# A change to a kernel

A Trainium2 kernel in Tile. Each change is traced through the code before it is run; then its result is given, and at the end why.

## The inputs

The reference program's inputs, by name, type and shape:

~~~text
x: float32 [1, 128, 256]
ctx_768: float32 [1, 12544, 192]
L0_xattn_Wq: float32 [256, 256]
L0_xattn_bq: float32 [256]
L0_xattn_Wk: float32 [192, 256]
L0_xattn_bk: float32 [256]
L0_xattn_Wv: float32 [192, 256]
L0_xattn_bv: float32 [256]
L0_xattn_W1: float32 [256, 512]
L0_xattn_b1: float32 [512]
L0_xattn_W2: float32 [512, 256]
L0_xattn_b2: float32 [256]
L0_attn_c_attn_w: float32 [256, 768]
L0_attn_c_attn_b: float32 [768]
L0_attn_c_proj_w: float32 [256, 256]
L0_attn_c_proj_b: float32 [256]
L0_ffn_Wg: float32 [256, 8]
L0_ffn_bg: float32 [8]
L0_ffn_W1: float32 [8, 256, 1024]
L0_ffn_b1: float32 [8, 1024]
L0_ffn_W2: float32 [8, 1024, 256]
L0_ffn_b2: float32 [8, 256]
L1_xattn_Wq: float32 [256, 1024]
L1_xattn_Wk: float32 [192, 1024]
L1_xattn_Wv: float32 [192, 1024]
L1_xattn_Wo: float32 [1024, 256]
L1_xattn_bo: float32 [256]
L1_attn_W: float32 [256, 256]
L1_ffn_router_kernel_DE: float32 [256, 8]
L1_ffn_kernel_gating_EDF: float32 [8, 256, 512]
L1_ffn_kernel_up_EDF: float32 [8, 256, 512]
L1_ffn_kernel_down_EFD: float32 [8, 512, 256]
~~~

## The kernel

This version passes the check below. Parts that the changes do not touch are left out, as marked.

~~~python
from contextlib import ExitStack, contextmanager
import concourse.bass as bass
import concourse.tile as tile
from concourse import mybir
from concourse.masks import make_identity
from concourse._compat import with_exitstack
F32 = mybir.dt.float32
AF = mybir.ActivationFunctionType
ALU = mybir.AluOpType
AX = mybir.AxisListType
P = 128
D = 256
C = 192
SK = 12544
NH = 16
NE = 8
KB = 512
SB = 1024
RING = 28
EPS = 1e-5
ROW_BV, ROW_XB2, ROW_AV, ROW_PROJ, ROW_BO, ROW_BG = 0, 256, 512, 768, 1024, 1280
ROWS = 1288
COL_BQ, COL_BK, COL_XB1, COL_AQK, COL_B1 = 0, 2, 4, 8, 12
COLS = 76
@with_exitstack
def perceiver(ctx: ExitStack, tc: tile.TileContext, a: dict, out: bass.AP):
    nc = tc.nc
    const = ctx.enter_context(tc.tile_pool(name="const", bufs=1))
    ring = ctx.enter_context(tc.tile_pool(name="ring", bufs=RING))
    xp = ctx.enter_context(tc.tile_pool(name="xp", bufs=2))
    small = ctx.enter_context(tc.tile_pool(name="small", bufs=4))
    banks = {}
    @contextmanager
    def psum_pool(name, w):
        with tc.tile_pool(name=name, bufs=2, space=bass.MemoryType.PSUM) as pool:
            banks["pool"], banks["w"] = pool, w
            yield pool
    def ps_s(name):
        return banks["pool"].tile([P, 2, KB], F32, tag="s", name=name)
    def ps_w(name):
        return banks["pool"].tile([P, KB], F32, tag="w", name=name, bufs=banks["w"])
    def slot(name):
        return ring.tile([P, 2 * KB], F32, tag="p", name=name)
    def slot_weight(name, ap):
        k, n = ap.shape
        t = slot(name)[:, : (k // P) * n].rearrange("p (c n) -> p c n", n=n)
        nc.sync.dma_start(t, ap.rearrange("(c p) n -> p c n", p=P))
        return t
    ps_wide, ps_t, ps_mm = ps_s, ps_w, ps_w
    def weight(pool, name, ap, tag=None):
        k, n = ap.shape
        t = pool.tile([P, k // P, n], F32, tag=tag or name, name=name)
        nc.sync.dma_start(t, ap.rearrange("(c p) n -> p c n", p=P))
        return t
    def context_weight(pool, name, ap):
        n = ap.shape[1]
        lo = pool.tile([P, n], F32, tag=name + "_lo", name=name + "_lo")
        hi = pool.tile([P, n], F32, tag=name + "_hi", name=name + "_hi")
        nc.sync.dma_start(lo, ap[0:P, :])
        nc.sync.dma_start(hi[0:64, :], ap[P:C, :])
        nc.sync.dma_start(hi[64:P, :], ap[P:C, :])
        return lo, hi
    ident = const.tile([P, P], F32, name="ident")
    make_identity(nc, ident)
    ones = const.tile([P, P], F32, name="ones")
    nc.gpsimd.memset(ones, 1.0)
    headmask = const.tile([P, 8], F32, name="headmask")
# ... lines 68 to 76 left out
    parity = const.tile([P, 2], F32, name="parity")
# ... lines 78 to 81 left out
    causal = const.tile([P, P], F32, name="causal")
# ... lines 83 to 87 left out
    rank = const.tile([P, NE], F32, name="rank")
    for e in range(NE):
        nc.gpsimd.memset(rank[:, e : e + 1], float(NE - e))
    eps = const.tile([P, 1], F32, name="eps")
    nc.gpsimd.memset(eps, EPS)
    rows = const.tile([1, ROWS], F32, name="rows")
    cols = const.tile([P, COLS], F32, name="cols")
    def add_row(ps, off, n, start=False, rows=rows):
        nc.tensor.matmul(ps, ones[0:1, :], rows[0:1, off : off + n], start=start, stop=True)
    def layernorm(x, name, bank=None):
        stats = small.tile([P, nc.vector.BN_STATS_DIM], F32, tag="bnst", name=name + "_st")
        nc.vector.bn_stats(stats, x)
        mv = small.tile([P, nc.vector.BN_AGGR_DIM], F32, tag="bnmv", name=name + "_mv")
        nc.vector.bn_aggr(mv, stats)
        std = small.tile([P, 1], F32, tag="std", name=name + "_std")
        nc.scalar.activation(std, mv[:, 1:2], AF.Sqrt, bias=eps)
        rstd = small.tile([P, 1], F32, tag="rstd", name=name + "_rstd")
        nc.vector.reciprocal(rstd, std)
        xn = xp.tile([P, D], F32, tag="xn", name=name)
        nc.vector.tensor_scalar(xn, x, mv[:, 0:1], rstd, ALU.subtract, ALU.mult)
        return xn, transposed(xp, xn, 2, name + "T", tag="xnT", bank=bank)
    def transposed(pool, t, n, name, tag, bank=None, **kw):
        tT = pool.tile([P, n, P], F32, tag=tag, name=name, **kw)
        for g in range(0, n, 4):
            m = min(4, n - g)
            pt = ps_t(f"{name}_ps{g}") if bank is None else bank
            for i in range(m):
                nc.tensor.transpose(pt[:, i * P : (i + 1) * P], t[:, (g + i) * P : (g + i + 1) * P], ident)
            nc.vector.tensor_copy(tT[:, g : g + m, :].rearrange("p c n -> p (c n)"), pt[:, : m * P])
        return tT
    def residual(x, ps, name):
        y = xp.tile([P, D], F32, tag="x", name=name)
        nc.vector.tensor_tensor(y, ps, x, ALU.add)
        return y
    def block_diagonal(pool, qT, chunk, qbd):
        nc.vector.tensor_tensor(
            qbd[:, 8 * chunk : 8 * chunk + 8, :],
            qT.unsqueeze(1).to_broadcast([P, 8, P]),
            headmask.unsqueeze(2).to_broadcast([P, 8, P]),
            ALU.mult,
        )
    def normalised(pool, acc, hd, name):
        rden = small.tile([P, NH], F32, tag="rden", name=name + "_rden")
        nc.vector.reciprocal(rden, acc[:, :, hd])
        o = pool.tile([P, NH, hd], F32, tag="o", name=name)
        nc.vector.tensor_tensor(
            o, acc[:, :, 0:hd], rden.unsqueeze(2).to_broadcast([P, NH, hd]), ALU.mult
        )
        return o.rearrange("p h d -> p (h d)")
    NS = (SK + SB - 1) // SB
    def load_context(pool, name, s, bufs, queue=None):
# ... lines 139 to 141 left out
        lo = pool.tile([P, SB], F32, tag="ctx_lo", name=name + "_lo", bufs=bufs)
        hi = pool.tile([P, SB // 2], F32, tag="ctx_hi", name=name + "_hi", bufs=bufs)
        queue = queue or nc.sync
        queue.dma_start(lo[:, :n], a["ctxT"][0:P, k0 : k0 + n])
        for r in range(2):
            queue.dma_start(
                hi[64 * r : 64 * r + 64, :h], a["ctxT"][P:C, k0 + r * h : k0 + (r + 1) * h]
            )
        return lo, hi, h
    def project_keys(name, wk, cx, j, bank=None):
        lo, hi, h = cx
        ps = [(bank or ps_w)(f"{name}_{r}") for r in range(2)]
        js = slice(j * P, (j + 1) * P)
        def tiled():
            for r in range(2):
                rs = slice(64 * r, 64 * r + 64)
                nc.tensor.matmul(ps[r][:, :h], wk[1][rs, js], hi[rs, :h], start=True, stop=False)
        def whole(r):
            nc.tensor.matmul(ps[r][:, :h], wk[0][:, js], lo[:, r * h : (r + 1) * h], start=False, stop=True)
        return ps, tiled, whole
    def project_values(name, wv, cx, j, bank=None):
        lo, hi, h = cx
        ps = [(bank or ps_w)(f"{name}_{r}") for r in range(2)]
        js = slice(j * P, (j + 1) * P)
        def tiled():
            for kc in range(h // P):
                ks = slice(kc * P, (kc + 1) * P)
                for r in range(2):
                    rs = slice(64 * r, 64 * r + 64)
                    nc.tensor.matmul(
                        ps[r][:, ks], hi[rs, ks], wv[1][rs, js], start=(kc == 0), stop=False,
                        skip_group_check=True,
                    )
        def whole(r):
            for kc in range(h // P):
                nc.tensor.matmul(
                    ps[r][:, kc * P : (kc + 1) * P], lo[:, r * h + kc * P : r * h + (kc + 1) * P],
                    wv[0][:, js], start=False, stop=True, skip_group_check=True,
                )
        return ps, tiled, whole
    def turned(pt, src):
        m = src.shape[1]
        for i in range(m):
            nc.tensor.transpose(pt[:, i * P : (i + 1) * P], src[:, i, :], ident)
        return pt[:, : m * P].rearrange("p (m q) -> p m q", q=P)
    def spread_column(dst, col):
        nc.tensor.transpose(dst, col.to_broadcast([P, P]), ident)
    def evacuated(i, dst, src):
        if i:
            nc.scalar.copy(dst, src)
        else:
            nc.vector.tensor_copy(dst, src)
    def router(logits, name):
        nmax = small.tile([P, 1], F32, tag="r_nmax", name=name + "_nmax")
        nc.vector.tensor_reduce(nmax, logits, AX.X, ALU.max, negate=True)
        pr = small.tile([P, NE], F32, tag="r_e", name=name + "_e")
        nc.scalar.activation(pr, logits, AF.Exp, bias=nmax)
        tot = small.tile([P, 1], F32, tag="r_tot", name=name + "_tot")
        nc.vector.tensor_reduce(tot, pr, AX.X, ALU.add)
        rtot = small.tile([P, 1], F32, tag="r_rtot", name=name + "_rtot")
        nc.vector.reciprocal(rtot, tot)
        prob = small.tile([P, NE], F32, tag="r_p", name=name + "_p")
        nc.vector.tensor_scalar(prob, pr, rtot, None, ALU.mult)
        best = []
        for i in range(2):
            m = small.tile([P, 1], F32, tag=f"r_m{i}", name=f"{name}_m{i}")
            nc.vector.tensor_reduce(m, prob, AX.X, ALU.max)
            at = small.tile([P, NE], F32, tag=f"r_at{i}", name=f"{name}_at{i}")
            nc.vector.scalar_tensor_tensor(at, prob, m, rank, ALU.is_equal, ALU.mult)
            first = small.tile([P, 1], F32, tag=f"r_first{i}", name=f"{name}_first{i}")
            nc.vector.tensor_reduce(first, at, AX.X, ALU.max)
            oh = small.tile([P, NE], F32, tag=f"r_oh{i}", name=f"{name}_oh{i}")
            nc.vector.tensor_scalar(oh, at, first, None, ALU.is_equal)
            best.append((m, oh))
            if i == 0:
                rest = small.tile([P, NE], F32, tag="r_rest", name=name + "_rest")
                nc.vector.scalar_tensor_tensor(rest, oh, -2.0, prob, ALU.mult, ALU.add)
                prob = rest
        return best
    def combined(best, ws, scale, name):
        w = small.tile([P, NE], F32, tag="r_w", name=name + "_w")
        nc.vector.tensor_scalar(w, best[0][1], ws[0], None, ALU.mult)
        w2 = small.tile([P, NE], F32, tag="r_w2", name=name + "_w2")
        nc.vector.scalar_tensor_tensor(w2, best[1][1], ws[1], w, ALU.mult, ALU.add)
        w3 = small.tile([P, NE], F32, tag="r_w3", name=name + "_w3")
        nc.vector.tensor_scalar(w3, w2, scale, None, ALU.mult)
        return w3
    with tc.tile_pool(name="l0w", bufs=1) as lw:
        x = xp.tile([P, D], F32, tag="x", name="x0")
        nc.sync.dma_start(x, a["x"][0])
        xwk = context_weight(lw, "xwk", a["L0_xattn_Wk"])
        nc.sync.dma_start(cols, a["cols"])
        xwq = slot_weight("xwq", a["L0_xattn_Wq"])
        xwv = context_weight(lw, "xwv", a["L0_xattn_Wv"])
        with tc.tile_pool(name="l0x", bufs=1) as work, ExitStack() as ps0:
            pp = ps0.enter_context(psum_pool("ps0", 2))
            AHEAD, LAG = 4, 13
            NV = 5
            sbs = [(j, s) for j in range(2) for s in range(NS)]
            groups = [(m, g) for m, (j, s) in enumerate(sbs) for g in range(min(SB, SK - s * SB) // 256)]
            per_octet = len(groups) // 2
            first = [t % per_octet % 10 == 0 for t in range(len(groups))]
            last = [t + 1 == len(groups) or first[t + 1] for t in range(len(groups))]
            range_of, start_of = [], []
            for t in range(len(groups)):
                if first[t]:
                    start_of.append(t)
                range_of.append(len(start_of) - 1)
            last_of = [t for t in range(len(groups)) if last[t]]
            kTs, ps, mx, spreads, kept, os, deferred = {}, {}, {}, {}, {}, {}, {}
            vs = [work.tile([P, 8, 152], F32, name=f"x0_v{i}") for i in range(NV)]
            for v in vs:
                nc.gpsimd.memset(v[:, :, 0:136].rearrange("p k (h d) -> p k h d", d=17)[:, :, :, 16:17], 1.0)
                nc.gpsimd.memset(v[:, :, 136:152], 1.0)
            NR = len(start_of)
            accs = work.tile([P, NR, 8, 17], F32, name="x0_accs")
            negmax = work.tile([P, NR, 8], F32, name="x0_negmax")
            ctxs = {}
            qz = work.tile([P, 2, 2, P], F32, name="x0_qz")
            def queries(j, xnT, pq):
                for c in range(2):
                    nc.tensor.matmul(
                        pq[:, :P], xwq[:, c, j * P : (j + 1) * P], xnT[:, c, :], start=(c == 0), stop=(c == 1)
                    )
                qT = work.tile([P, P], F32, tag="qT", name=f"x0_qT{j}")
                nc.vector.tensor_scalar(
                    qT, pq[:, :P], cols[:, COL_BQ + j : COL_BQ + j + 1], 0.25, ALU.add, ALU.mult
                )
                for u in range(2):
                    nc.vector.tensor_scalar(qz[:, j, u, :], qT, parity[:, u : u + 1], None, ALU.mult)
            def bank_m(name):
                return pp.tile([P, KB], F32, tag="m", name=name, bufs=1)
            def bank_o(name):
                return pp.tile([P, KB], F32, tag="o", name=name, bufs=1)
            def spare(name):
                return bank_o(name) if name.endswith("_1") else bank_m(name)
            def behind(t):
                return ((1, 2), (3, 4), (5, 6), (7,))[t] if t < 4 else (t + AHEAD,)
            def pieces(t):
                if t >= len(groups):
                    return []
                m, g = groups[t]
                j, s = sbs[m]
                if g == 0:
                    ctxs[m] = load_context(work, f"x0_ctx{m}", s, 2, None if m else nc.scalar)
                    kTs[m] = work.tile([P, SB], F32, tag="kT", name=f"x0_kT{m}", bufs=3)
                lo, hi, h = ctxs[m]
                v = vs[m % NV]
                bias = cols[:, COL_BK + j : COL_BK + j + 1]
                work_of = {"k": ([], [], []), "v": ([], [], [])}
                filling = t < LAG - 1 + AHEAD
                def keys_out(r, src):
                    dst = kTs[m][:, r * h : (r + 1) * h]
                    if filling:
                        nc.scalar.activation(dst, src[:, :h], AF.Identity, bias=bias)
                    else:
                        nc.vector.tensor_scalar(dst, src[:, :h], bias, None, ALU.add)
                def values_out(r, src):
                    n = h // P
                    dst = v[:, r * n : (r + 1) * n, 0:136].rearrange("p k (h d) -> p k h d", d=17)[:, :, :, 0:16]
                    evacuated(filling, dst, src[:, :h].rearrange("p (k h d) -> p k h d", h=8, d=16))
                def first_half(kind, make, w, evacuate):
                    bank = spare if kind == "v" and m < 2 else None
                    unit = make(f"x0_{kind}{m}", w, ctxs[m], j, bank)
                    tiled, whole, out = work_of[kind]
                    tiled.append(unit[1])
                    whole.append(lambda: unit[2](0))
                    out.append(lambda: evacuate(0, unit[0][0]))
                    deferred[m, kind] = lambda: unit[2](1), lambda: evacuate(1, unit[0][1])
                def second_half(kind):
                    for part, f in zip(work_of[kind][1:], deferred.pop((m, kind))):
                        part.append(f)
                short = s == NS - 1
                if g == 0:
                    first_half("k", project_keys, xwk, keys_out)
                if g == 1 or short:
                    second_half("k")
                if g == 2 or short:
                    first_half("v", project_values, xwv, values_out)
                if g == 3 or short:
                    second_half("v")
                return [f for kind in "kv" for part in work_of[kind] for f in part]
            def scores(t):
                m, g = groups[t]
                st = [ps_s(f"x0_s{t}_{k}") for k in range(2)]
                for c in range(2):
                    ks = slice((2 * g + c) * P, (2 * g + c + 1) * P)
                    for i in range(4):
                        rs = slice(32 * i, 32 * i + 32)
                        nc.tensor.matmul(
                            st[i // 2][:, i % 2, 256 * c : 256 * c + 256], kTs[m][rs, ks],
                            qz[rs, sbs[m][0]].rearrange("p u q -> p (u q)"), start=True, stop=True,
                        )
                return st
            def keep(t, st):
                b = range_of[t]
                ps[t] = [slot(f"x0_p{t}_{k}") for k in range(2)]
                if t == start_of[b] + 1:
                    mx[b] = work.tile([P, 2, 2, KB], F32, tag="mx", name=f"x0_mx{b}")
                for k in range(2):
# ... lines 342 to 346 left out
                    if b:
                        nc.vector.tensor_tensor(m, st[1 - k], old, ALU.max)
                if b == 0 and not first[t]:
                    for k in range(2):
                        m = mx[b][:, k]
                        new, old = (ps[i][k].rearrange("p (a n) -> p a n", a=2) for i in (t, t - 1))
                        nc.vector.tensor_tensor(m, new, old if t == 1 else m, ALU.max)
            def fold(b):
                spreads[b] = work.tile([P, 4, 256], F32, tag="spread", name=f"x0_spread{b}", bufs=2)
                for k in (1, 0):
                    dst, m = spreads[b][:, 2 * k : 2 * k + 2], mx[b][:, k].rearrange("p a (c n) -> p a c n", c=2)
                    if last_of[b] - start_of[b] < 9:
                        nc.vector.tensor_reduce(dst, m.rearrange("p a c n -> p a n c"), AX.X, ALU.max)
                    else:
                        nc.vector.tensor_tensor(dst, m[:, :, 0], m[:, :, 1], ALU.max)
            def range_maximum(b):
                for k in (1, 0):
                    free = last_of[b] + 1 - LAG + 2 >= start_of[b] - 1
                    pt = bank_m(f"x0_mt{b}_1") if k and free else ps_w(f"x0_mt{b}_{k}")
                    for a in range(2):
                        for u in range(2):
                            n0 = (2 * a + u) * P
                            nc.tensor.transpose(pt[:, n0 : n0 + P], spreads[b][:, 2 * k + a, u * P : (u + 1) * P], ident)
                    nc.vector.tensor_reduce(
                        negmax[:, b].rearrange("p (u i) -> p i u", u=2)[:, 2 * k : 2 * k + 2],
                        pt.rearrange("p (a u q) -> p a u q", a=2, u=2), AX.X, ALU.max, negate=True,
                    )
            def range_spread(b):
                pbs = [x.rearrange("p (a n) -> p a n", a=2) for x in (ps_w(f"x0_mb{b}"), bank_m(f"x0_m{b}"))]
                kept[b] = pbs
                for k in range(2):
                    for i in range(2):
                        for u in range(2):
                            h = 4 * u + 2 * k + i
                            spread_column(pbs[k][:, i, u * P : (u + 1) * P], negmax[:, b, h : h + 1])
                return pbs
            def range_spread_out(b, pbs):
                for k in range(2):
                    n = 2 - k
                    nc.scalar.copy(spreads[b][:, 2 * k : 2 * k + n], pbs[k][:, :n])
            def shares(t):
                if range_of[t] == NR - 1:
                    return 1, 0
                return (2, 1) if t + LAG - 1 < len(groups) else (2, 0)
            def shift(engine, t, k, banks, by):
                if banks.stop > banks.start:
                    v = ps[t][k].rearrange("p (a c n) -> p a c n", a=2, c=2)[:, banks]
                    n = banks.stop - banks.start
                    engine.tensor_tensor(v, v, by[:, banks].unsqueeze(2).to_broadcast([P, n, 2, 256]), ALU.add)
            def shifted_gpsimd(t):
                for k in range(2):
                    shift(nc.gpsimd, t, k, slice(0, shares(t)[k]), spreads[range_of[t]][:, 2 * k :])
            def shifted_vector(t):
                for k in range(2):
                    shift(nc.vector, t, k, slice(shares(t)[k], 2), kept[range_of[t]][k])
            def exponent(t, k):
                nc.scalar.activation(ps[t][k], ps[t][k], AF.Exp)
            def attend(t):
                m, g = groups[t]
                b = range_of[t]
                if first[t]:
                    os[b] = bank_o(f"x0_o{b}")
                p = ps.pop(t)
                v = vs[m % NV]
                for c in range(2):
                    for u in range(2):
                        for i in range(4):
                            n0 = KB * (i % 2) + 256 * c + P * u
                            nc.tensor.matmul(
                                os[b][32 * i : 32 * i + 32, u * P : (u + 1) * P],
                                v[:, 2 * g + c, 17 * (2 * i + u) : 17 * (2 * i + u) + 32],
                                p[i // 2][:, n0 : n0 + P],
                                start=(first[t] and c == 0 and u == 0), stop=(last[t] and c == 1),
                                skip_group_check=True,
                            )
            def collected(b):
                oT = work.tile([P, 2, P], F32, tag="oT", name=f"x0_oT{b}", bufs=1)
                nc.vector.tensor_copy(oT.rearrange("p u q -> p (u q)"), os.pop(b)[:, 0:256])
                return oT
            def gather(b, oT):
                pt = turned(ps_w(f"x0_ot{b}"), oT)
                nc.vector.tensor_copy(
                    accs[:, b].rearrange("p (u i) d -> p u i d", u=2),
                    pt.rearrange("p u (i d) -> p u i d", i=4)[:, :, :, 0:17],
                )
            with tc.manual_schedule():
                for f in pieces(0):
                    f()
                early = ps_s("x0_early")
                _, xnT = layernorm(x, "ln0", early[:, 0])
                queries(0, xnT, early[:, 1])
                oTs = {}
                spread_at = {max(l + 2, l0 + LAG - 2): b for b, (l0, l) in enumerate(zip(start_of, last_of))}
                for t in range(len(groups) + LAG + 1):
                    e, o = t - LAG + 1, t - LAG
                    e = e if 0 <= e < len(groups) else None
                    o = o if 0 <= o < len(groups) else None
                    st = scores(t) if t < len(groups) else None
                    ended = range_of[t - 1] if 1 <= t < len(groups) + 1 and last[t - 1] else None
                    b = spread_at.get(t)
                    spread = range_spread(b) if b is not None else None
                    if e is not None:
                        shifted_gpsimd(e)
                        if first[e]:
# ... lines 451 to 453 left out
                    if spread:
                        range_spread_out(b, spread)
                    if e is not None:
                        for k in range(2):
                            exponent(e, k)
                    if ended is not None:
                        fold(ended)
                    if 0 <= t - LAG + 2 < len(groups) and not first[t - LAG + 2]:
                        shifted_vector(t - LAG + 2)
                    ahead = [f for n in behind(t) for f in pieces(n)]
                    same = False
                    if o is not None and ahead:
                        (m, g), (mo, go) = groups[t + AHEAD], groups[o]
                        short = sbs[m][1] == NS - 1
                        same = m % NV == mo % NV and (short or g == 3 or (g == 2 and go < 2))
                    for f in () if same else ahead:
                        f()
                    if o is not None:
                        attend(o)
                        if last[o]:
                            oTs[range_of[o]] = collected(range_of[o])
                    for f in ahead if same else ():
                        f()
                    if ended is not None:
                        range_maximum(ended)
                    if t == 5:
                        queries(1, xnT, bank_m("x0_pq1"))
                    elif t == 8:
                        nc.sync.dma_start(rows, a["rows"])
                    if t > LAG and last[t - LAG - 1]:
                        g = range_of[t - LAG - 1]
                        gather(g, oTs.pop(g))
            ps0.close()
            ctx.enter_context(psum_pool("ps1", 4))
            with tc.manual_schedule():
                xw1 = slot_weight("xw1", a["L0_xattn_W1"])
                xw2 = slot_weight("xw2", a["L0_xattn_W2"])
                pb = ps_mm("bvb_ps")
                add_row(pb[:, :D], ROW_BV, D, start=True)
                kw = slot("k0_wk_lo"), slot("k0_wk_hi")
                nc.sync.dma_start(kw[0], a["L1_xattn_Wk"][0:P, :])
# ... lines 495 to 497 left out
                def load_pair(n):
                    hi = slot(f"k0_hi{n}")
                    for s in range(n, min(n + 2, NS)):
                        k0, h = s * SB, min(SB, SK - s * SB) // 2
                        lo = slot(f"k0_lo{s}")
                        nc.sync.dma_start(lo[:, : 2 * h], a["ctxT"][0:P, k0 : k0 + 2 * h])
                        hs = hi[:, (s - n) * KB : (s - n) * KB + h]
                        for r in range(2):
                            nc.sync.dma_start(
                                hs[64 * r : 64 * r + 64, :], a["ctxT"][P:C, k0 + r * h : k0 + (r + 1) * h]
                            )
                        pairs[s] = lo, hs, h
                def first_keys():
                    out = None
                    for s in range(NS):
                        if out:
                            out()
                        h = pairs[s][2]
                        pk, tiled, whole = project_keys(f"k0_{s}", kw, pairs[s], 0)
                        firstk[s] = slot(f"k0_{s}")
                        tiled()
                        yield
                        whole(0)
                        yield
                        whole(1)
                        def out(s=s, h=h, pk=pk):
                            for r in range(2):
                                nc.scalar.copy(firstk[s][:, r * h : (r + 1) * h], pk[r][:, :h])
# ... lines 526 to 528 left out
                def fill(n):
                    for i in range(n):
                        next(steps, None)
# ... lines 532 to 540 left out
                allneg = small.tile([P, 2, 8], F32, tag="allneg", name="x0_allneg")
# ... lines 542 to 556 left out
                for j in range(2):
                    rden = small.tile([P, 8], F32, tag="rden", name=f"x0_rden{j}")
# ... lines 559 to 578 left out
                for f in range(4):
                    nc.vector.tensor_scalar(
                        hT[:, f, :], ph[:, f * P : (f + 1) * P], cols[:, COL_XB1 + f : COL_XB1 + f + 1], 0.0,
                        ALU.add, ALU.max,
                    )
                fill(1)
                py = ps_mm("x0_py")
                for f in range(4):
                    nc.tensor.matmul(py[:, :D], hT[:, f, :], xw2[:, f, :], start=(f == 0), stop=False)
                add_row(py[:, :D], ROW_XB2, D)
                x = residual(x, py[:, :D], "x1")
                fill(3)
                _, xnT = layernorm(x, "ln1")
        def expert_weights(e):
            return (
                [slot_weight(f"f0_w1_{e}_{c}", a["L0_ffn_W1"][e, c * P : (c + 1) * P]) for c in range(2)],
                [slot_weight(f"f0_w2_{e}_{c}", a["L0_ffn_W2"][e, c * 512 : (c + 1) * 512]) for c in range(2)],
            )
        experts = {}
        with tc.tile_pool(name="l0a", bufs=1) as work, tc.manual_schedule():
# ... lines 599 to 601 left out
            qbd = work.tile([P, NH, P], F32, tag="qbd", name="a0_qbd")
            kT = work.tile([P, 2, P], F32, name="a0_kT")
            for j in (0, 2, 1, 3):
# ... lines 605 to 610 left out
                if j < 2:
                    qT = work.tile([P, P], F32, tag="qT", name=f"a0_qT{j}", bufs=2)
# ... lines 613 to 617 left out
            for c in range(2):
                nc.tensor.matmul(pv[:, :D], xnT[:, c, :], caw[c][:, 0, 2 * D : 3 * D], start=(c == 0), stop=False)
            add_row(pv[:, :D], ROW_AV, D)
            v = work.tile([P, NH, 17], F32, name="a0_v")
            nc.gpsimd.memset(v[:, :, 16:17], 1.0)
            acc = work.tile([P, NH, 17], F32, name="a0_acc")
            ps = []
            for g in range(2):
                st = ps_wide(f"a0_s{g}").rearrange("p a (b n) -> p (a b) n", n=P)
                for e in range(8):
                    nc.tensor.matmul(st[:, e, :], qbd[:, 8 * g + e, :], kT[:, g, :], start=True, stop=True)
                sm = work.tile([P, 8, P], F32, tag="sm", name=f"a0_sm{g}", bufs=2)
                nc.vector.tensor_tensor(sm, st, causal.unsqueeze(1).to_broadcast([P, 8, P]), ALU.add)
                nmax = small.tile([P, 8], F32, tag="a_nmax", name=f"a0_nmax{g}")
                nc.vector.tensor_reduce(nmax, sm, AX.X, ALU.max, negate=True)
                p = work.tile([P, 8, P], F32, tag="ap", name=f"a0_p{g}", bufs=2)
                for e in range(8):
                    nc.scalar.activation(p[:, e], sm[:, e], AF.Exp, bias=nmax[:, e : e + 1])
                ps.append(p)
            nc.vector.tensor_copy(v[:, :, 0:16], pv[:, :D].rearrange("p (h d) -> p h d", d=16))
            fill(3)
            load_pair(8)
            for g in range(2):
# ... lines 641 to 645 left out
                for e in range(8):
                    nc.tensor.matmul(
                        av[:, e * 17 : (e + 1) * 17], pT[:, e, :], v[:, 8 * g + e, :], start=True, stop=True
                    )
                nc.vector.tensor_copy(
# ... lines 651 to 658 left out
            for c in range(2):
                nc.tensor.matmul(py[:, :D], oT[:, c, :], cpw[:, c, :], start=(c == 0), stop=False)
            add_row(py[:, :D], ROW_PROJ, D)
            x = residual(x, py[:, :D], "x2")
            fill(4)
    lw = ctx.enter_context(tc.tile_pool(name="l1w", bufs=1))
# ... lines 665 to 667 left out
    b2 = lw.tile([NE, D], F32, name="f0_b2")
    nc.sync.dma_start(b2, a["L0_ffn_b2"])
    with tc.tile_pool(name="l0f", bufs=2) as work, tc.manual_schedule():
# ... lines 671 to 674 left out
        for c in range(2):
            nc.tensor.matmul(pl[:, :NE], xnT[:, c, :], wg[:, c, :], start=(c == 0), stop=False)
        add_row(pl[:, :NE], ROW_BG, NE)
        def up(e):
            w1 = experts[e][0]
            st = ps_wide(f"f0_h{e}").rearrange("p a (b n) -> p (a b) n", n=P)
            for f in range(8):
                for c in range(2):
                    nc.tensor.matmul(
                        st[:, f, :], w1[c][:, 0, f * P : (f + 1) * P], xnT[:, c, :], start=(c == 0), stop=(c == 1)
                    )
            return st
        def between(e, st):
            hb = work.tile([P, 8, P], F32, tag="hb", name=f"f0_hb{e}")
            b1 = cols[:, COL_B1 + 8 * e : COL_B1 + 8 * e + 8]
            nc.vector.tensor_tensor(hb, st, b1.unsqueeze(2).to_broadcast([P, 8, P]), ALU.add)
            hT = work.tile([P, 8, P], F32, tag="hT", name=f"f0_hT{e}")
            nc.scalar.activation(hT, hb, AF.Gelu_apprx_tanh)
            return hT
        def down(e, hT):
            w2 = experts[e][1]
            py = ps_mm(f"f0_py{e}")
            for f in range(8):
                nc.tensor.matmul(py[:, :D], hT[:, f, :], w2[f // 4][:, f % 4, :], start=(f == 0), stop=(f == 7))
            return py
        st = up(0)
        best = router(pl[:, :NE], "f0")
        den = small.tile([P, 1], F32, tag="den", name="f0_den")
        nc.vector.tensor_scalar(den, best[0][0], best[1][0], 1e-6, ALU.add, ALU.add)
        rden = small.tile([P, 1], F32, tag="rden1", name="f0_rden")
# ... lines 705 to 707 left out
        for e in range(NE):
# ... lines 709 to 711 left out
            if e == 0:
                pt = ps_t("f0_weT_ps")
                nc.tensor.transpose(pt[0:NE, 0:P], we, ident)
                weT = lw.tile([NE, P], F32, name="f0_weT")
                nc.vector.tensor_copy(weT, pt[0:NE, 0:P])
            py = down(e, hT)
            if e == 0:
                pb = ps_mm("f0_pb")
                nc.tensor.matmul(pb[:, :D], weT, b2, start=True, stop=True)
                x = residual(x, pb[:, :D], "x3_b")
            if e + 3 < NE:
# ... lines 723 to 726 left out
            y = xp.tile([P, D], F32, tag="x", name=f"x3_{e}")
# ... lines 728 to 730 left out
    with tc.tile_pool(name="l1x", bufs=1) as work:
        ywk = context_weight(work, "ywk", a["L1_xattn_Wk"])
        ywv = context_weight(work, "ywv", a["L1_xattn_Wv"])
        PASSES, LAG = NH // 2, NS + 1
        periods = [(j, s) for j in range(PASSES) for s in range(NS)]
        NP = len(periods)
        ctxs, kTs, vs, ps, mx, sums, spreads, os = {}, {}, {}, {}, {}, {}, {}, {}
        folded, negm = {}, {}
        qT = work.tile([P, 8, P], F32, name="x1_qT")
# ... lines 740 to 744 left out
            def queries(j0, j1):
                pq = ps_mm(f"x1_pq{j0}")
                for j in range(j0, j1):
                    for c in range(2):
                        nc.tensor.matmul(
                            pq[:, (j - j0) * P : (j - j0 + 1) * P], ywq[c][:, 0, j * P : (j + 1) * P],
                            xnT[:, c, :], start=(c == 0), stop=(c == 1),
                        )
                nc.vector.tensor_scalar(
                    qT[:, j0:j1, :].rearrange("p j n -> p (j n)"), pq[:, : (j1 - j0) * P], 0.125, None, ALU.mult
                )
            queries(0, 1)
        oT = work.tile([P, 8, P], F32, name="x1_oT")
        def tiles_of(s):
            n = min(SB, SK - s * SB) // P
            return [(0, 4), (4, 4)] if n == 8 else [(0, n)]
        def context(t):
            ctxs[t] = load_context(work, f"x1_ctx{t}", (t + 1) % NS, 2)
        def keys(t):
            j, s = periods[t]
            kTs[t] = work.tile([P, SB], F32, tag="kT", name=f"x1_kT{t}", bufs=2)
            cx = ctxs[t - 1]
            h = cx[2]
            pk, tiled, whole = project_keys(f"x1_k{t}", ywk, cx, j)
            def out(r):
                dst = kTs[t][:, r * h : (r + 1) * h]
                if r:
                    nc.scalar.copy(dst, pk[r][:, :h])
                else:
                    nc.vector.tensor_copy(dst, pk[r][:, :h])
            return tiled, whole, out
        def values(t):
            j, s = periods[t]
            vs[t] = work.tile([P, 8, P], F32, tag="v", name=f"x1_v{t}", bufs=3)
            cx = ctxs[t + LAG - 2]
            n = cx[2] // P
            pv, tiled, whole = project_values(f"x1_v{t}", ywv, cx, j)
            def out(r):
                nc.scalar.copy(
                    vs[t][:, r * n : (r + 1) * n, :].rearrange("p k d -> p (k d)"), pv[r][:, : n * P]
                )
            return tiled, whole, out
        def scores(t):
            j, s = periods[t]
            sts = []
            for i, (c0, n) in enumerate(tiles_of(s)):
                st = ps_s(f"x1_s{t}_{i}")
                for c in range(n):
                    ks = slice((c0 + c) * P, (c0 + c + 1) * P)
                    for u in range(2):
                        rs = slice(64 * u, 64 * u + 64)
                        nc.tensor.matmul(
                            st[:, u, c * P : (c + 1) * P], kTs[t][rs, ks], qT[rs, j, :], start=True, stop=True
                        )
                sts.append(st[:, :, : n * P])
            return sts
        def scores_kept(p, n):
            return p.rearrange("p (a n) -> p a n", a=2)[:, :, : n * P]
        def keep(t, sts, between=None):
            j, s = periods[t]
            ps[t] = [slot(f"x1_p{t}_{i}") for i in range(len(sts))]
            if s == 0:
                mx[j] = work.tile([P, 2, KB], F32, tag="mx", name=f"x1_mx{j}")
            def copy(i):
                nc.scalar.copy(scores_kept(ps[t][i], sts[i].shape[2] // P), sts[i])
            def maximum(i):
                n = sts[i].shape[2] // P
                if s == 0 and i == 0:
                    return
                old = scores_kept(ps[t][0], 4) if s == 0 else mx[j][:, :, : n * P]
                nc.vector.tensor_tensor(mx[j][:, :, : n * P], sts[i], old, ALU.max)
            if j == 0:
                for i in range(len(sts)):
                    copy(i)
                for i in range(len(sts)):
                    if s or i:
                        n = sts[i].shape[2] // P
                        m = mx[j][:, :, : n * P]
                        old = scores_kept(ps[t][0], 4) if s == 0 else m
                        nc.vector.tensor_tensor(m, scores_kept(ps[t][i], n), old, ALU.max)
                return
            copy(0)
            if between is not None:
                between()
            if len(sts) == 2:
# ... lines 830 to 832 left out
        def fold(j):
            folded[j] = work.tile([P, 2, P], F32, tag="folded", name=f"x1_folded{j}")
            nc.vector.tensor_reduce(folded[j], mx[j].rearrange("p a (c q) -> p a q c", q=P), AX.X, ALU.max)
        def pass_maximum(j):
            pt = turned(ps_w(f"x1_mt{j}"), folded[j])
            negm[j] = small.tile([P, 2], F32, tag="negm", name=f"x1_negm{j}")
            nc.vector.tensor_reduce(negm[j], pt, AX.X, ALU.max, negate=True)
        def pass_spread(j):
            spreads[j] = work.tile([P, 2, P], F32, tag="spread", name=f"x1_spread{j}", bufs=2)
            pb = ps_w(f"x1_mb{j}")
            for u in range(2):
                spread_column(pb[:, u * P : (u + 1) * P], negm[j][:, u : u + 1])
            nc.scalar.copy(spreads[j].rearrange("p u q -> p (u q)"), pb[:, : 2 * P])
        def shifted(t):
            j, s = periods[t]
            for p, (c0, n) in zip(ps[t], tiles_of(s)):
                v = p.rearrange("p (a c q) -> p a c q", a=2, q=P)[:, :, :n, :]
                engine = nc.gpsimd if j < PASSES - 1 else nc.vector
                engine.tensor_tensor(
                    v, v, spreads[j].unsqueeze(2).to_broadcast([P, 2, n, P]), ALU.add
                )
        def exponents(t):
            j, s = periods[t]
            for p, (c0, n) in zip(ps[t], tiles_of(s)):
                v = scores_kept(p, n)
                nc.scalar.activation(v, v, AF.Exp)
        def attend(t):
            j, s = periods[t]
            o = ps_w(f"x1_o{t}")
            total = sum(n for c0, n in tiles_of(s))
            for p, (c0, n) in zip(ps[t], tiles_of(s)):
                for c in range(n):
                    for u in range(2):
                        us = slice(64 * u, 64 * u + 64)
                        n0 = KB * u + c * P
                        nc.tensor.matmul(
                            o[us, 0:P], vs[t][:, c0 + c, us], p[:, n0 : n0 + P], start=(c0 + c == 0),
                            stop=(c0 + c == total - 1), skip_group_check=True,
                        )
            return o
        def added(t, i):
# ... lines 874 to 878 left out
            if j == PASSES - 1:
                if s == 0 and i == 0:
                    sums[j] = work.tile([P, 2, KB], F32, tag="wide", name=f"x1_sums{t}")
# ... lines 882 to 887 left out
            part = work.tile([P, 2, P], F32, tag="part", name=f"x1_part{t}_{i}", bufs=3)
            nc.vector.tensor_reduce(part, v, AX.X, ALU.add)
            if s == 0 and i == 0:
                sums[j] = part
                return
            total = work.tile([P, 2, P], F32, tag="sums", name=f"x1_sums{t}_{i}", bufs=2)
            nc.gpsimd.tensor_tensor(total, sums[j], part, ALU.add)
            sums[j] = total
        def attended(t, o):
            j, s = periods[t]
            if s == 0:
                os[j] = work.tile([P, P], F32, tag="o", name=f"x1_oacc{j}", bufs=2)
                nc.vector.tensor_copy(os[j], o[:, 0:P])
            else:
                nc.vector.tensor_tensor(os[j], o[:, 0:P], os[j], ALU.add)
        def pass_end(j):
            pd = ps_w(f"x1_den{j}")
            n = sums[j].shape[2] // P
            for c in range(n):
                for u in range(2):
                    nc.tensor.matmul(
                        pd[64 * u : 64 * u + 64, 0:P], ones[:, 0:64], sums[j][:, u, c * P : (c + 1) * P],
                        start=(c == 0), stop=(c == n - 1), skip_group_check=True,
                    )
            nc.vector.reciprocal(pd[:, 0:P], pd[:, 0:P])
            nc.vector.tensor_tensor(oT[:, j, :], os[j], pd[:, 0:P], ALU.mult)
# ... lines 914 to 949 left out
                def evicted():
                    k[2](1)
                    for r in range(2):
                        v[2](r)
# ... lines 954 to 985 left out
        py = ps_mm("x1_py")
# ... lines 987 to 990 left out
    with tc.tile_pool(name="l1a", bufs=1) as work:
# ... lines 992 to 995 left out
        wsum = work.tile([P, D], F32, name="a1_wsum")
        nc.scalar.copy(wsum, pc[:, :D])
        ps = ps_mm("a1_ps")
        for c in range(2):
            nc.tensor.matmul(ps[:, :P], xnT[:, c, :], xnT[:, c, :], start=(c == 0), stop=(c == 1))
        nmax = small.tile([P, 1], F32, tag="s_nmax", name="a1_nmax")
        nc.vector.tensor_reduce(nmax, ps[:, :P], AX.X, ALU.max, negate=True)
        nb = small.tile([P, 1], F32, tag="s_nb", name="a1_nb")
        nc.vector.tensor_scalar(nb, nmax, 1.0 / 16.0, None, ALU.mult)
        ex = work.tile([P, P], F32, name="a1_e")
        nc.scalar.activation(ex, ps[:, :P], AF.Exp, bias=nb, scale=1.0 / 16.0)
        tot = small.tile([P, 1], F32, tag="s_tot", name="a1_tot")
        nc.vector.tensor_reduce(tot, ex, AX.X, ALU.add)
        rtot = small.tile([P, 1], F32, tag="s_rtot", name="a1_rtot")
        nc.vector.reciprocal(rtot, tot)
        pr = work.tile([P, P], F32, name="a1_p")
        nc.vector.tensor_scalar(pr, ex, rtot, None, ALU.mult)
        vac = work.tile([P, P], F32, name="a1_vac")
        nc.vector.scalar_tensor_tensor(vac, pr, 0.01, pr, ALU.is_lt, ALU.mult)
        vs = small.tile([P, 1], F32, tag="s_vs", name="a1_vs")
        nc.vector.tensor_reduce(vs, vac, AX.X, ALU.add)
        sp = work.tile([P, P], F32, name="a1_sp")
        nc.vector.tensor_tensor(sp, pr, vac, ALU.subtract)
        ss = small.tile([P, 1], F32, tag="s_ss", name="a1_ss")
        nc.vector.tensor_reduce(ss, sp, AX.X, ALU.add)
        ss1 = small.tile([P, 1], F32, tag="s_ss1", name="a1_ss1")
        nc.vector.tensor_scalar(ss1, ss, 1e-9, None, ALU.add)
        rs = small.tile([P, 1], F32, tag="s_rs", name="a1_rs")
        nc.vector.reciprocal(rs, ss1)
        spn = work.tile([P, P], F32, name="a1_spn")
# ... lines 1026 to 1030 left out
        vs1 = small.tile([P, 1], F32, tag="s_vs1", name="a1_vs1")
        nc.vector.tensor_scalar(vs1, vs, 0.01, None, ALU.mult)
        y = xp.tile([P, D], F32, tag="x", name="x5")
        nc.vector.scalar_tensor_tensor(y, wsum, vs1, x, ALU.mult, ALU.add)
        x = y
    with tc.tile_pool(name="l1f", bufs=2) as work:
# ... lines 1037 to 1041 left out
        dif = small.tile([P, 1], F32, tag="dif", name="f1_dif")
        nc.vector.tensor_tensor(dif, best[1][0], best[0][0], ALU.subtract)
        e2 = small.tile([P, 1], F32, tag="e2", name="f1_e2")
        nc.scalar.activation(e2, dif, AF.Exp)
        den = small.tile([P, 1], F32, tag="den", name="f1_den")
        nc.vector.tensor_scalar(den, e2, 1.0, None, ALU.add)
        rden = small.tile([P, 1], F32, tag="rden1", name="f1_rden")
        nc.vector.reciprocal(rden, den)
        we = combined(best, (1.0, e2), rden, "f1")
        for e in range(NE):
# ... lines 1052 to 1061 left out
            act = work.tile([P, 512], F32, tag="act", name=f"f1_act{e}")
            nc.scalar.activation(act, st[:, 0, :], AF.Silu)
            fuse = work.tile([P, 4, P], F32, tag="fuse", name=f"f1_fuse{e}")
# ... lines 1065 to 1068 left out
            y = xp.tile([P, D], F32, tag="x", name=f"x6_{e}")
# ... lines 1070 to 1072 left out
_AS_GIVEN = [
# ... lines 1074 to 1078 left out
def kernel(**inputs):
# ... lines 1080 to 1103 left out
    for name, v in lay.items():
        v = np.ascontiguousarray(v)
        arrays[f"in_{name}_dram"] = v
        aps[name] = nc.dram_tensor(
            f"in_{name}_dram", v.shape, mybir.dt.from_np(v.dtype), kind="ExternalInput"
        ).ap()
    out = nc.dram_tensor("out_0_dram", (1, P, D), F32, kind="ExternalOutput").ap()
# ... lines 1111 to 1115 left out
~~~

## The check

Each version is built for the chip and then run in the instruction-level simulator with its race detector on. The run must end, and the outputs must be finite and agree with the reference within bounds. A version can fail by a data race, a semaphore race, a deadlock, NaN or inf, wrong values, a read of memory that it has not written, or a refusal by the build. The simulator fills memory that was never written with NaN and refuses most reads of bytes that still belong to an earlier tile. Tile gives a tile its slot at its first write; tiles of one tag take their slots in the order in which the code first writes them, while other ready work may be reordered; a deadlock over slots is found when the kernel is built. The race detector takes semaphore waits and drains, with what follows from them, as order. Queue order serves between TensorE's matmuls and transposes, except in the row-tile case below; on another engine it does not order a compute instruction's write after an earlier compute instruction's read, whatever the distance. It also counts as data races, when nothing orders them, two engines on one PSUM bank and 32-partition quadrant, reads included; two matmuls from different row tiles of one tiling mode into one bank and quadrant; and two Pool instructions in which different Q7 cores both read or both write the same 16 partitions, the cores being counted from each operand's start partition. A wait on an engine's compute instruction covers its earlier compute instructions. Most reads of SBUF or PSUM bytes last written under another tensor's name are refused, padding included.

## Change 1, to the kernel above

~~~diff
--- before.py
+++ after.py
@@ -148,18 +148,27 @@
                 hi[64 * r : 64 * r + 64, :h], a["ctxT"][P:C, k0 + r * h : k0 + (r + 1) * h]
             )
         return lo, hi, h
-    def project_keys(name, wk, cx, j, bank=None):
+    def project_keys(name, wk, cx, j, bank=None, of=1):
         lo, hi, h = cx
         ps = [(bank or ps_w)(f"{name}_{r}") for r in range(2)]
         js = slice(j * P, (j + 1) * P)
         def tiled():
-            for r in range(2):
-                rs = slice(64 * r, 64 * r + 64)
-                nc.tensor.matmul(ps[r][:, :h], wk[1][rs, js], hi[rs, :h], start=True, stop=False)
-        def whole(r):
-            nc.tensor.matmul(ps[r][:, :h], wk[0][:, js], lo[:, r * h : (r + 1) * h], start=False, stop=True)
+            for i in range(of):
+                n = slice(i * h // of, (i + 1) * h // of)
+                for r in range(2):
+                    rs = slice(64 * r, 64 * r + 64)
+                    nc.tensor.matmul(
+                        ps[r][:, n], wk[1][rs, js], hi[rs, n], start=(i == 0), stop=False, skip_group_check=True
+                    )
+        def whole(r, parts=range(of)):
+            for i in parts:
+                n = h // of
+                nc.tensor.matmul(
+                    ps[r][:, i * n : (i + 1) * n], wk[0][:, js], lo[:, r * h + i * n : r * h + (i + 1) * n],
+                    start=False, stop=True, skip_group_check=True,
+                )
         return ps, tiled, whole
-    def project_values(name, wv, cx, j, bank=None):
+    def project_values(name, wv, cx, j, bank=None, of=1):
         lo, hi, h = cx
         ps = [(bank or ps_w)(f"{name}_{r}") for r in range(2)]
         js = slice(j * P, (j + 1) * P)
@@ -172,8 +181,9 @@
                         ps[r][:, ks], hi[rs, ks], wv[1][rs, js], start=(kc == 0), stop=False,
                         skip_group_check=True,
                     )
-        def whole(r):
-            for kc in range(h // P):
+        def whole(r, parts=range(of)):
+            n = h // P // of
+            for kc in range(parts.start * n, parts.stop * n):
                 nc.tensor.matmul(
                     ps[r][:, kc * P : (kc + 1) * P], lo[:, r * h + kc * P : r * h + (kc + 1) * P],
                     wv[0][:, js], start=False, stop=True, skip_group_check=True,
@@ -275,8 +285,11 @@
                 return pp.tile([P, KB], F32, tag="o", name=name, bufs=1)
             def spare(name):
                 return bank_o(name) if name.endswith("_1") else bank_m(name)
+            spread_at = {max(l + 2, l0 + LAG - 2): b for b, (l0, l) in enumerate(zip(start_of, last_of))}
+            def shared(t):
+                return t > 0 and (last[t - 1] or (t > LAG and last[t - LAG - 1]) or t + 1 in spread_at)
             def behind(t):
-                return ((1, 2), (3, 4), (5, 6), (7,))[t] if t < 4 else (t + AHEAD,)
+                return ((2,), (3, 4), (5, 6), (7,))[t] if t < 4 else (t + AHEAD,)
             def pieces(t):
                 if t >= len(groups):
                     return []
@@ -288,7 +301,6 @@
                 lo, hi, h = ctxs[m]
                 v = vs[m % NV]
                 bias = cols[:, COL_BK + j : COL_BK + j + 1]
-                work_of = {"k": ([], [], []), "v": ([], [], [])}
                 filling = t < LAG - 1 + AHEAD
                 def keys_out(r, src):
                     dst = kTs[m][:, r * h : (r + 1) * h]
@@ -300,27 +312,32 @@
                     n = h // P
                     dst = v[:, r * n : (r + 1) * n, 0:136].rearrange("p k (h d) -> p k h d", d=17)[:, :, :, 0:16]
                     evacuated(filling, dst, src[:, :h].rearrange("p (k h d) -> p k h d", h=8, d=16))
-                def first_half(kind, make, w, evacuate):
+                def unit(kind):
+                    if kind == "k":
+                        make, w, out = project_keys, xwk, keys_out
+                    else:
+                        make, w, out = project_values, xwv, values_out
                     bank = spare if kind == "v" and m < 2 else None
-                    unit = make(f"x0_{kind}{m}", w, ctxs[m], j, bank)
-                    tiled, whole, out = work_of[kind]
-                    tiled.append(unit[1])
-                    whole.append(lambda: unit[2](0))
-                    out.append(lambda: evacuate(0, unit[0][0]))
-                    deferred[m, kind] = lambda: unit[2](1), lambda: evacuate(1, unit[0][1])
+                    return make(f"x0_{kind}{m}", w, ctxs[m], j, bank, 1 if s == NS - 1 else 2), out
+                def first_half(kind):
+                    (banks, tiled, whole), out = deferred[m, kind] = unit(kind)
+                    if shared(t - AHEAD):
+                        return [tiled, lambda: whole(0), lambda: out(0, banks[0])]
+                    return [tiled, lambda: whole(0, range(0, 1))]
                 def second_half(kind):
-                    for part, f in zip(work_of[kind][1:], deferred.pop((m, kind))):
-                        part.append(f)
-                short = s == NS - 1
-                if g == 0:
-                    first_half("k", project_keys, xwk, keys_out)
-                if g == 1 or short:
-                    second_half("k")
-                if g == 2 or short:
-                    first_half("v", project_values, xwv, values_out)
-                if g == 3 or short:
-                    second_half("v")
-                return [f for kind in "kv" for part in work_of[kind] for f in part]
+                    (banks, tiled, whole), out = deferred.pop((m, kind))
+                    rest = [lambda: whole(0, range(1, 2)), lambda: out(0, banks[0])]
+                    return (rest if not shared(t - 1 - AHEAD) else []) + [lambda: whole(1), lambda: out(1, banks[1])]
+                if s == NS - 1:
+                    both = [unit(kind) for kind in "kv"]
+                    return [
+                        f for (banks, tiled, whole), out in both for f in (
+                            tiled, lambda whole=whole: whole(0), lambda whole=whole: whole(1),
+                            lambda out=out, banks=banks: out(0, banks[0]),
+                            lambda out=out, banks=banks: out(1, banks[1]),
+                        )
+                    ]
+                return (first_half, second_half)[g % 2]("kv"[g // 2])
             def scores(t):
                 m, g = groups[t]
                 st = [ps_s(f"x0_s{t}_{k}") for k in range(2)]
@@ -430,13 +447,14 @@
                     pt.rearrange("p u (i d) -> p u i d", i=4)[:, :, :, 0:17],
                 )
             with tc.manual_schedule():
-                for f in pieces(0):
+                (tiled, lo0), (lo1, k_out, *left) = pieces(0), pieces(1)
+                for f in (tiled, lo0, lo1):
                     f()
                 early = ps_s("x0_early")
                 _, xnT = layernorm(x, "ln0", early[:, 0])
+                k_out()
                 queries(0, xnT, early[:, 1])
                 oTs = {}
-                spread_at = {max(l + 2, l0 + LAG - 2): b for b, (l0, l) in enumerate(zip(start_of, last_of))}
                 for t in range(len(groups) + LAG + 1):
                     e, o = t - LAG + 1, t - LAG
                     e = e if 0 <= e < len(groups) else None
@@ -460,12 +478,12 @@
                         fold(ended)
                     if 0 <= t - LAG + 2 < len(groups) and not first[t - LAG + 2]:
                         shifted_vector(t - LAG + 2)
-                    ahead = [f for n in behind(t) for f in pieces(n)]
+                    ahead = left + [f for n in behind(t) for f in pieces(n)]
+                    left = []
                     same = False
                     if o is not None and ahead:
                         (m, g), (mo, go) = groups[t + AHEAD], groups[o]
-                        short = sbs[m][1] == NS - 1
-                        same = m % NV == mo % NV and (short or g == 3 or (g == 2 and go < 2))
+                        same = g % 2 == 0 or (m % NV == mo % NV and g == 3)
                     for f in () if same else ahead:
                         f()
                     if o is not None:
~~~

### Trace

1. The diff, hunk by hunk.
- `project_keys` gains `of`. `tiled` splits columns into `of` parts with `start=(i == 0)`, and `whole` takes `parts`.
- `project_values` gains `of`, and `whole(r, parts)` covers part of the chunks.
- `spread_at` moves up, `shared(t)` is new, and `behind(0)` becomes `(2,)`.
- `pieces` is rebuilt: `unit`, `first_half`, `second_half`, and a separate list for the short super-block. It touches tags `w`, `m`, `o`, `kT` and the tiles `vs`.
- Prologue: `pieces(0)` and `pieces(1)` are unpacked, `k_out()` follows the layernorm, and `left` goes to period 0.
- Loop: `ahead = left + ...`, and `same` becomes `g % 2 == 0 or (m % NV == mo % NV and g == 3)`.

2. Sizes. NS = 13. The last super-block has 256 keys, so h = 128 and one group. Each j has 12*4+1 = 49 groups, 98 in total. `first` holds at 0, 10, 20, 30, 40, 49, 59, 69, 79, 89. `last` holds at 9, 19, 29, 39, 48, 58, 68, 78, 88, 97. `spread_at` keys are 11, 21, 31, 41, 51, 60, 70, 80, 90, 100. PSUM: `s` 2x2 banks, `w` 2, `m` 1, `o` 1, which is 8 as before.

3. Do the split key matmuls accumulate rightly? h = 512, of = 2. For i = 0, `start=True` writes columns 0:256 of `ps[r]` and clears the bits of the whole bank. For i = 1, `start=False` writes 256:512, where the bits are clear, so it overwrites and sets them. The Trainium skill's PSUM page states this: a matmul without first_mm overwrites where the bit is clear. `whole` then adds on both halves. Row tile 0-63 writes only `ps[0]` and 64-127 only `ps[1]`, so no bank sees two row tiles. `whole` is a full-height matmul, later in TensorE's order.

4. Index arithmetic of `whole`. Keys: n = 256; part 1 gives `ps[r][:, 256:512]` and `lo[:, r*512+256 : r*512+512]`. Values: n = 4//2 = 2; range(1, 2) gives kc 2, 3. The default range(2) gives 0..3. Short block, of = 1: keys n = 128, values n = 1, kc 0. Layer 1 and `first_keys` leave of = 1, so for keys one matmul of width h, as before.

5. Python names. `(banks, tiled, whole), out = deferred[m, kind] = unit(kind)` stores when the piece is built, so a following second half can pop it, also within one comprehension. The lambdas of the two halves close over locals of their own call. The short list binds `whole`, `out`, `banks` as defaults. `LAG` is rebound to NS+1 only in layer 1, after the last call of `shared`.

6. Prologue. `pieces(0)`: `shared(-4)` is False since t > 0 fails, so two functions. `pieces(1)`: `rest` plus two, four functions; `left` = `whole(1)`, `out(1)`. `k_out` fills kT columns 0:512. `scores(0)` reads 0:256. Columns 512:1024 are written in period 0 and first read by `scores(2)`. Nothing unwritten is read there. The early `s` tile is released by `queries(0)` before `st[1]` needs a slot.

7. Do banks `m` and `o` collide during filling? v0 runs in periods 0 and 1 (pieces 2, 3), and v1 in periods 2 and 3 (pieces 6, 7). `queries(1)` takes `m` in period 5, the first `range_maximum` in 10, the first `attend` in 13. In period 1, piece 3 ends v0 and piece 4 begins k1 in `w`, whose k0 tiles ended in period 0. No overlap.

8. Can an unshared unit hold both `w` banks while another `w` tile is wanted? A first half emitted in period p holds both until the ahead block of p+1. Other `w` tiles in that window: `range_maximum` in p (`last[p-1]`), `gather` in p (`p > LAG and last[p-LAG-1]`), `range_spread` at the start of p+1 (`p+1 in spread_at`). `shared` lists exactly these. `range_maximum` and `gather` of p+1 come after ahead under either value of `same`.
Trip p = 10: piece 14, v3, g = 2; `last[9]` is true, so `whole(0)` and `out(0)` finish there and one bank is free for mt0_0 and, in 11, for mb0. Piece 15 asks `shared(15-1-4)` = `shared(10)`, the same answer, so r = 0 is not repeated.
Trip p = 49: piece 53, k14; `last[48]` is true; `free` is 38 >= 39, False, so both mt4 tiles pass in turn through the one free bank, each reduced before the next.
Final range: `kept[9]` keeps its `w` bank from period 100, while the last piece is in 93. The slot cycle does not form.

9. Short block. Period 44, piece 48: k12 is tiled, wholes, outs; then v12. The k12 tiles are read before v12's first write. Unit v11 ended in 43. Period 93, piece 97, follows v24 in 92 likewise.

10. `vs` is hand-rotated with NV = 5, so program order decides the values. Is a v overwritten before its attends?
- m up to 11: attends of m-5 run in periods 4m-7..4m-4, writes from 4m-2 at the earliest. Ahead of nothing live.
- m = 13..17: t0 = 4m-3. The g = 2 piece is in period 4m-5, g = 3 in 4m-4. Attends of m-5 (up to block 11) reach go = 3 in 4m-4. A shared g = 2 writes chunks 0-3 in 4m-5, whose readers go = 0, 1 were in 4m-7 and 4m-6. In 4m-4, m and mo agree mod 5 and g == 3, so `same` puts all writes after `attend`. Chunks 0-3 may also be written then.
- m = 12: period 44 writes chunks 0 and 1; their reader of m = 7 was in 41.
- m = 25: period 93, g = 0, so after the attend of block 20's go = 3.
- m = 17 replaces short block 12, attended in 61, and writes from 64.

11. Do the late evacuations reach their readers? k of m is out by period t0-3, scored from t0. v is out by t0-1, attended from t0+13. ctx of m loads at t0-4; ctx m-2's last reader is its v second half, for m = 13 that is period 43 against 45. kT with bufs=3: kT14 is first written near period 49, and kT11's last scores were in 47.

12. Does the wider `same` create a cycle? With `same`, `attend` and `collected` precede the projection. `attend` needs `ps`, `vs` and bank `o`; none depends on the projection issued that period. `collected` frees `o` on VectorE before `keys_out`. All waits point backward in program order.

13. Engines. Evacuations stay on ScalarE or VectorE with fp32 PSUM sources; TensorE writes only PSUM. TensorE on one `w` bank and a reader of the other are in separate banks, and same-tile accesses are tracked. `load_context` and the code after `if first[e]:` are partly left out and are not judged.

14. Weighing. No fault was met. The riskiest new access is the half-finished bank pair carried into the next period, closed by the three terms of `shared` matching the three `w` users. Next is the v overwrite in period 4m-4, closed by `g == 3` in `same`. The forecast is a pass, the residue being the unprinted lines.

Verdict before the run: it passes the check (chance of passing: 90 in 100).

### Result

The version passed the check. It also gave the right result on a Trainium2 chip.

## Why change 1 passed

A near version deadlocked:

~~~text
DeadlockException: Deadlock detected!
Tile x0_ctx5_lo_719 (needed by I-721, InstDMACopy from kernel.py::145) is waiting for a slot of tag 'ctx_lo' of pool 'l0x' (bufs=2); all of that tag's slots are held by x0_ctx3_lo_419, x0_ctx4_lo_551.
Tile x0_mt0_0_486 (needed by I-487, InstMatmult from kernel.py::378) is waiting for a slot of tag 'w' of pool 'ps0' (bufs=2); all of that tag's slots are held by x0_v3_0_468, x0_v3_1_469.
If the tiles on a line above must be live at the same time, raise bufs= for their tag or give some of them another tag.
  line 1122, in kernel: with tile.TileContext(nc) as tc:
~~~

From that version to this one (the hunks that bear on the fault; 4 others are left out):

~~~diff
--- before.py
+++ after.py
@@ -282,4 +286,7 @@
             def spare(name):
                 return bank_o(name) if name.endswith("_1") else bank_m(name)
+            spread_at = {max(l + 2, l0 + LAG - 2): b for b, (l0, l) in enumerate(zip(start_of, last_of))}
+            def shared(t):
+                return t > 0 and (last[t - 1] or (t > LAG and last[t - LAG - 1]) or t + 1 in spread_at)
             def behind(t):
                 return ((2,), (3, 4), (5, 6), (7,))[t] if t < 4 else (t + AHEAD,)
@@ -311,14 +318,15 @@
                     else:
                         make, w, out = project_values, xwv, values_out
-                    return make(f"x0_{kind}{m}", w, ctxs[m], j, spare if kind == "v" and m < 2 else None), out
+                    bank = spare if kind == "v" and m < 2 else None
+                    return make(f"x0_{kind}{m}", w, ctxs[m], j, bank, 1 if s == NS - 1 else 2), out
                 def first_half(kind):
                     (banks, tiled, whole), out = deferred[m, kind] = unit(kind)
-                    return [tiled, lambda: whole(0, range(0, 1), 2)]
+                    if shared(t - AHEAD):
+                        return [tiled, lambda: whole(0), lambda: out(0, banks[0])]
+                    return [tiled, lambda: whole(0, range(0, 1))]
                 def second_half(kind):
                     (banks, tiled, whole), out = deferred.pop((m, kind))
-                    return [
-                        lambda: whole(0, range(1, 2), 2), lambda: out(0, banks[0]),
-                        lambda: whole(1), lambda: out(1, banks[1]),
-                    ]
+                    rest = [lambda: whole(0, range(1, 2)), lambda: out(0, banks[0])]
+                    return (rest if not shared(t - 1 - AHEAD) else []) + [lambda: whole(1), lambda: out(1, banks[1])]
                 if s == NS - 1:
                     both = [unit(kind) for kind in "kv"]
~~~

The near version stopped in period 10. Piece 14 is the first half of v3 and takes both slots of tag `w`. `range_maximum(0)` then needs one of them for `x0_mt0_0`, while v3's second half is piece 15, in period 11.

`shared(10)` is true through `last[t - 1]`, since `last[9]` holds. So `first_half` returns `[tiled, lambda: whole(0), lambda: out(0, banks[0])]`: `x0_v3_0` is finished, evacuated and released before the transposes of `x0_mt0_0`. `second_half` asks `shared(t - 1 - AHEAD)`, the same period, so bank 0 is not finished twice.

The near version always returned `[tiled, lambda: whole(0, range(0, 1), 2)]` and left both evacuations to the next piece. Its message names exactly this: `x0_mt0_0` waits for a slot of `w` held by `x0_v3_0` and `x0_v3_1`. Under `tc.manual_schedule()` the instructions that would release them stand behind the waiting matmul. The `ctx_lo` line is likely the consequence: ctx3 stays held because v3's second half, its last reader, never comes up.

The deciding rule comes from the message and the code: a slot frees only after its tile's last access, and under `tc.manual_schedule()`, with no other slot of the tag free, neither that access nor anything it depends on may be queued behind the instruction that wants the slot.

The trace in hindsight. The forecast was right. Step 8 decided it: it took the three `w` users that can fall between the two halves and matched each to a term of `shared`, with period 10 worked out, the very place of the near deadlock. Recounted: `spread_at` keys 11 to 100, `free` for range 4 as 38 >= 39, piece 53 as k14, the last piece in period 93. One step is too general: step 11 does not hold for m = 0 and 1. By `behind`, piece 4 loads ctx1 in period 1 and piece 5 finishes k1 in period 2, where the formulas give 0 and 1, and k0 and v0 end in periods 0 and 1. The readers still come later (`scores(4)` for k1, `scores(2)` for the second half of k0, `attend(0)` in period 13 for v0), so the verdict does not change.

The result settles the doubts over slot cycles (steps 8, 9, 12) and over the overwrite of v in period 4m-4 (step 10), which omits m = 18 to 24; there attends end in 4m-7 and writes begin in 4m-5 at the earliest. Step 13 left unprinted lines unjudged.

To carry over. When a hand-ordered kernel stretches a unit that holds every slot of a PSUM tag across two periods, list each other user of that tag between its first write and last evacuation, and check that a slot is released, in program order, before each one.
